# A change to a kernel

A Trainium2 kernel in raw Bass. Each change is traced through the code before it is run; then its result is given, and at the end why.

## The inputs

The reference program's inputs, by name, type and shape:

~~~text
x: float32 [3125, 64]
src: int32 [53125]
dst: int32 [53125]
edge_attr_64: float32 [53125, 64]
L0_gnn_W: float32 [64, 64]
L1_gnn_W_msg: float32 [2, 192, 128]
L1_gnn_b_msg: float32 [2, 128]
L1_gnn_W_ih: float32 [2, 128, 192]
L1_gnn_W_hh: float32 [2, 64, 192]
L1_gnn_b_ih: float32 [2, 192]
L1_gnn_b_hh: float32 [2, 192]
~~~

## The kernel

This version passes the check below. Parts that the changes do not touch are left out, as marked.

~~~python
from contextlib import ExitStack
import concourse.bass as bass
from concourse import mybir
N, H, E = 3125, 64, 53125
P = 125
NB = N // P
EC = E // P
GD, WIN = 5, 128
NG = N // GD
SD, SC = 25, 4
NS = N // SD
SWIN = SC * 128
XMAX2 = float(2 ** 30)
LO = 2048.0
EPS = 1e-5
TILE = 4 * P
NT = 7
STEP = 2 * P
ITS = N // STEP
SG, SS, SU = STEP // GD, STEP // SD, 13
LG, LS, LU = SG // 2, SS // 2, 7
BATCHES = tuple((8 * i, 8 if i < 5 else 10) for i in range(6))
UCREDIT = 6
BR = 35
PARTS = ((0, 16), (16, 24), (24, NB))
SS_SP = 8
UBANK = (0, 1, 2, 3, 6)
KW = 126
def blocks_of(t):
    return range(4 * t, min(4 * t + 4, NB))
class Chain:
    def __init__(self, eng, sem, base=0):
        self.eng, self.sem, self.n, self.base = eng, sem, 0, base
    def add(self, ins):
        self.n += 1
        ins.then_inc(self.sem, 1)
    def wait(self):
        self.eng.wait_ge(self.sem, self.base + self.n)
    def done(self, ins):
        self.add(ins)
        self.wait()
def build(nc, x, src, dst, e, w0, w_msg, b_msg, w_ih, w_hh, b_ih, b_hh, out):
    f32, f16, bf16, i32 = mybir.dt.float32, mybir.dt.float16, mybir.dt.bfloat16, mybir.dt.int32
    ALU, ACT = mybir.AluOpType, mybir.ActivationFunctionType
    ctx = ExitStack()
    with ctx:
        def sb(name, shape, dt=f32):
            return ctx.enter_context(nc.sbuf_tensor(name, shape, dt))
        def sem(name):
            return ctx.enter_context(nc.semaphore(name))
        big = sb("big", [128, (NB * N + 1) // 2])
        HE = sb("HE", [128, N])
# ... lines 53 to 55 left out
        rnode = sb("rnode", [128, NB])
        X0 = sb("X0", [128, NB, H])
# ... lines 58 to 69 left out
        def carve(base):
            at = [0]
            def take(n, dt=f32):
                words = n if dt in (f32, i32) else (n + 1) // 2
                piece = base[:, at[0]:at[0] + words]
                at[0] += words
                assert at[0] <= base.shape[1], at[0]
                return piece if dt == f32 else piece.bitcast(dt)[:, 0:n]
            return take
        take = carve(work)
# ... lines 80 to 86 left out
        one_hi = [t(m * KW, bf16).rearrange("p (g k) -> p g k", g=m) for t, m in ((more, 8), (more, 8), (take, 10))]
        one_e_flat = take(SS * SC * SD)
        one_e = one_e_flat.rearrange("p (c s d) -> p s c d", s=SS, c=SC)
        xparts = take(NB * 2 * H, f16).rearrange("p (b f) -> p b f", b=NB)
        ering = take(SS * SC * H).rearrange("p (s c f) -> p s c f", s=SS, c=SC)
        gsum = more(STEP)
        estart_i = more(NS, i32)
        take = carve(work)
        parts = [take(NB * 2 * H, f16).rearrange("p (b f) -> p b f", b=NB) for _ in range(2)]
        H1 = take(NB * H).rearrange("p (b f) -> p b f", b=NB)
        agg = [take(TILE) for _ in range(2)]
        rz = take(4 * 2 * H).rearrange("p (b f) -> p b f", b=4)
        cand = take(4 * H).rearrange("p (b f) -> p b f", b=4)
        rest = take(4 * H).rearrange("p (b f) -> p b f", b=4)
        bst = take(6 * 4).rearrange("p (b s) -> p b s", b=4)
        rdiag = take(TILE).rearrange("p (b c) -> p b c", c=P)
        take = carve(big)
        dst_i = take(EC + 1, i32)
        src_i = take(EC, i32)
        dst_f, src_f = take(EC + 1), take(EC)
        q5, hi_f, tmp_f, key = take(EC), take(EC), take(EC), take(EC)
        last_start = take(6)
        thr = take(6)
        gbase = take(NG)
        sbase = take(NS)
# ... lines 112 to 121 left out
        ok_e = take(SC * NS).rearrange("p (s c) -> p s c", c=SC)
        xsq = take(NB * H).rearrange("p (b f) -> p b f", b=NB)
        same, step1 = take(EC), take(EC)
        stats, bad, bad1 = take(5), take(5), take(1)
# ... lines 126 to 147 left out
        PS = ctx.enter_context(nc.psum_tensor("PS", [128, 8, 512], f32))
        def bank(b, cols=512, rows=128, n=1):
            return PS[0:rows, b, 0:cols] if n == 1 else PS[0:rows, b:b + n, 0:cols]
        one_eb = one_e_flat.bitcast(bf16).rearrange("p (c n t) -> p c n t", c=SC, t=2)
        W_LOADS = 16 * (2 + 2 * 6)
        key_dram = nc.dram_tensor("key_scratch", [E], f32).ap()
        h_dram = nc.dram_tensor("h_scratch", [N, H], f32).ap()
# ... lines 155 to 170 left out
        unit_ready, unit_free = sem("unit_ready"), sem("unit_free")
        esum_ready, esum_free = sem("esum_ready"), sem("esum_free")
        e_in = [sem(f"e_in{i}") for i in range(SS)]
        e_used = sem("e_used")
        estart_ready = sem("estart_ready")
        parts_ready = sem("parts_ready")
        sweep_ready, agg_ready = sem("sweep_ready"), sem("agg_ready")
        gates_ready, gates_free = sem("gates_ready"), sem("gates_free")
        var_ready, std_ready = sem("var_ready"), sem("std_ready")
        rz_ready, cand_ready, tanh_ready = sem("rz_ready"), sem("cand_ready"), sem("tanh_ready")
        h_ready, rest_ready, rest_used = sem("h_ready"), sem("rest_ready"), sem("rest_used")
        ht_ready, he_ready = sem("ht_ready"), sem("he_ready")
        xhigh_ready, xrest_ready, x_whole = sem("xhigh_ready"), sem("xrest_ready"), sem("x_whole")
        rdiag_ready, gvar_ready, gstd_ready = sem("rdiag_ready"), sem("gvar_ready"), sem("gstd_ready")
        gsum_ready, gsum_copied, gcn_ready, gcn_used = sem("gsum_ready"), sem("gsum_copied"), sem("gcn_ready"), sem("gcn_used")
        gback_ready, gback_used = sem("gback_ready"), sem("gback_used")
        spread_ready, rdeg_ready, emean_ready = sem("spread_ready"), sem("rdeg_ready"), sem("emean_ready")
        idx_ok, estage_in = sem("idx_ok"), sem("estage_in")
        cand_used, w0t_ready = sem("cand_used"), sem("w0t_ready")
        y_ready, out_done = sem("y_ready"), sem("out_done")
        gen_c, stage_in, gone_ready, gused = sem("gen_c"), sem("stage_in"), sem("gone_ready"), sem("gused")
        pass_zeroed, pass_done, sums_ready = sem("pass_zeroed"), sem("pass_done"), sem("sums_ready")
        gz_ready, hstore, idx_set, neg_ready = sem("gz_ready"), sem("hstore"), sem("idx_set"), sem("neg_ready")
        block = ctx.enter_context(nc.Block())
        @block.sync
        def _(sp):
            sp.dma_start(dst_i[0:P, 0:EC], dst.rearrange("(p c) -> p c", c=EC)).then_inc(dst_in, 16)
            sp.wait_ge(consts, 1)
            sp.dma_start(dst_i[0:P - 1, EC:EC + 1], dst[EC:E].rearrange("(p c) -> p c", c=EC)[:, 0:1],
                         allow_slow_non_contiguous=True).then_inc(dst_in, 16)
            sp.dma_start(src_i[0:P, :], src.rearrange("(p c) -> p c", c=EC)).then_inc(src_in, 16)
            sp.dma_start(X0[0:P, :, :], x.rearrange("(b p) f -> p b f", p=P)).then_inc(x_in, 16)
            sp.wait_ge(key_ready, 1)
            sp.dma_start(key_dram.rearrange("(p c) -> p c", c=EC), key[0:P, :]).then_inc(key_out, 16)
            def load_windows(it, first, end, wait):
                for k in range(first, end, 4):
                    here = range(k, min(k + 4, end))
                    _, starts = nc.values_load_multi_w_load_instructions(
                        estart_i[0:1, bass.ds(it * SS + k, len(here))], engines=[mybir.EngineType.SP],
                        min_val=0, max_val=E - SWIN)
                    for s, at in zip(here, starts):
                        if wait:
                            sp.wait_ge(e_used, it * SS + (s + 1 - SS))
                        sp.dma_start(ering[:, s, :, :],
                                     e[bass.ds(at, SWIN), :].rearrange("(p c) f -> p c f", c=SC)
                                     ).then_inc(e_in[s], 16)
            def usual():
                sp.wait_ge(estart_ready, 1)
                load_windows(0, 0, SS_SP, False)
                with sp.Fori(1, ITS) as it:
                    load_windows(it, 0, SS_SP, True)
                load_windows(ITS, 0, LS, True)
            def general():
                sp.wait_ge(gz_ready, 2)
                e3 = e.rearrange("(p c) f -> p c f", c=EC)
                with sp.Fori(0, EC) as c:
                    sp.wait_ge(gused, c + (EC + 1))
                    sp.dma_start(stage[0:P, H:2 * H], e3[:, bass.ds(c, 1), :].rearrange("p c f -> p (c f)")
                                 ).then_inc(estage_in, 16)
                for r, hbuf in ((1, X0), (2, H1)):
                    sp.wait_ge(h_ready, NT * r)
                    sp.dma_start(h_dram3, hbuf[0:P, :, :]).then_inc(hstore, 16)
                    sp.wait_ge(hstore, 16 * r)
# ... lines 234 to 244 left out
        def _(pool):
# ... lines 246 to 312 left out
            def load_windows(it, first, end, wait):
                for k in range(first, end, 4):
                    here = range(k, min(k + 4, end))
                    _, starts = nc.values_load_multi_w_load_instructions(
                        estart_i[0:1, bass.ds(it * SS + k, len(here))], engines=[mybir.EngineType.Pool],
                        min_val=0, max_val=E - SWIN)
                    for s, at in zip(here, starts):
                        if wait:
                            pool.wait_ge(e_used, it * SS + (s + 1 - SS))
                        pool.dma_start(ering[:, s, :, :],
                                     e[bass.ds(at, SWIN), :].rearrange("(p c) f -> p c f", c=SC)
                                     ).then_inc(e_in[s], 16)
            def general():
# ... lines 326 to 333 left out
                for r in range(3):
                    if r:
                        pool.wait_ge(hstore, 16 * r)
                    table = x if r == 0 else h_dram
                    with pool.Fori(0, EC) as c:
                        pool.wait_ge(gused, c + ((2 + r) * EC + 1))
                        pool.tensor_copy(idx_now[0:P, :], src_i[0:P, bass.ds(c, 1)]).then_inc(idx_set, 1)
                        pool.wait_ge(idx_set, c + (r * EC + 1))
                        pool.sem_inc(idx_ok, 1)
                        pool.indirect_dma_start(out=stage[0:P, 0:H], out_offset=None, in_=table,
                                                in_offset=bass.IndirectOffsetOnAxis(ap=idx_now[0:P, 0:1], axis=0)
                                                ).then_inc(stage_in, 16)
            pool.wait_ge(flag_ready, 1)
            bad_inputs = pool.value_load(flag[0:1, 0:1], min_val=0, max_val=5)
            with pool.If(bad_inputs == 0):
                pool.wait_ge(xhigh_ready, 1)
                nc.gpsimd.tensor_tensor(X0[0:P, :, :], X0[0:P, :, :], xparts[0:P, :, 0:H], ALU.subtract
                                        ).then_inc(xrest_ready, 1)
                load_windows(0, SS_SP, SS, False)
                pool.wait_ge(parts_ready, 1)
                nc.gpsimd.tensor_tensor(X0[0:P, :, :], X0[0:P, :, :], xparts[0:P, :, 0:H], ALU.add
                                        ).then_inc(x_whole, 1)
                with pool.Fori(1, ITS) as it:
                    load_windows(it, SS_SP, SS, True)
                for t in range(NT):
                    cols = slice(TILE * t, TILE * t + len(blocks_of(t)) * P)
                    pool.wait_ge(rdeg_ready, t + 1)
                    nc.gpsimd.tensor_tensor(HE[H:128, cols], HE[H:128, cols], rdeg[H:128, cols], ALU.mult
                                            ).then_inc(emean_ready, 1)
            with pool.Else():
                general()
        @block.vector
        def _(dve):
            ch = Chain(dve, dve_c)
            v = nc.vector
            MAGIC = 12582912.0
            dve.wait_ge(dst_in, 32)
            ch.done(v.tensor_copy(dst_f[0:P, :], dst_i[0:P, :]))
            dve.wait_ge(consts, 25)
            v.tensor_scalar(diag[0:P, 0:P], ident[0:P, 0:P], dst_f[0:P, 0:1], None, ALU.mult).then_inc(first_diag, 1)
            ch.done(v.tensor_scalar(q5[0:P, :], dst_f[0:P, 0:EC], 0.2, -0.4, ALU.mult, ALU.add))
            ch.done(v.tensor_scalar(q5[0:P, :], q5[0:P, :], MAGIC, -MAGIC, ALU.add, ALU.add))
            dve.wait_ge(first_row, 1)
# ... lines 377 to 388 left out
            ch.done(v.scalar_tensor_tensor(tmp_f[0:P, :], q5[0:P, :], float(NB * GD - GD), tmp_f[0:P, :], ALU.mult, ALU.add))
            v.scalar_tensor_tensor(key[0:P, :], tmp_f[0:P, :], 128.0, src_f[0:P, :], ALU.mult, ALU.add).then_inc(key_ready, 1)
            for k in range(2):
                dve.wait_ge(found[k], 3 * 16)
# ... lines 393 to 438 left out
            def one_hots(it, i, ng):
                first, size = BATCHES[i]
                m = min(size, ng - first)
                if m <= 0:
                    return
                dve.wait_ge(unit_ready, it * SU + (UCREDIT + (2 * (i - 2) if i > 2 else (-5, -3, 0)[i])))
                for two, codes in ((one_lo[i % 3], lo2), (one_hi[i % 3], hi2)):
                    v.tensor_tensor(
                        two[:, 0:m, 0:KW].rearrange("p g (k t) -> p g k t", t=2),
                        codes[:, bass.ds(it * SG + first, m), :].unsqueeze(2).to_broadcast([128, m, KW // 2, 2]),
                        iota_k[:, 0:KW].rearrange("p (k t) -> p k t", t=2).unsqueeze(1).to_broadcast([128, m, KW // 2, 2]),
                        ALU.is_equal).then_inc(one_ready, 1)
            def one_es(it, ns):
                dve.wait_ge(esum_ready, it + 1)
                for k in range(0, ns, 5):
                    v.tensor_tensor(one_e[:, k:k + 5, :, :],
                                    ecode[:, bass.ds(it * SS + k, 5), :].unsqueeze(3).to_broadcast([128, 5, SC, SD]),
                                    iota_d.unsqueeze(1).unsqueeze(1).to_broadcast([128, 5, SC, SD]),
                                    ALU.is_equal).then_inc(onee_ready, 1)
            def build_step(it, ng, ns):
                for i in range(6):
                    one_hots(it, i, ng)
                    if i == 2:
                        one_es(it, ns)
            def spread(t):
                blks = blocks_of(t)
                if t:
                    dve.wait_ge(spread_ready, t)
                v.tensor_tensor(rdiag[0:P, 0:len(blks), :], ident[0:P, 0:P].unsqueeze(1).to_broadcast([P, len(blks), P]),
                                rnode[0:P, blks[0]:blks[-1] + 1].unsqueeze(2).to_broadcast([P, len(blks), P]),
                                ALU.mult).then_inc(rdiag_ready, 1)
            def mean(S, t, gen):
                if S < NT and not gen:
# ... lines 472 to 482 left out
            def moments(y, t):
                for i, b in enumerate(blocks_of(t)):
                    ch.add(v.bn_stats(bst[0:P, i, :], y[0:P, b, :]))
                ch.wait()
                for i, b in enumerate(blocks_of(t)):
                    ch.add(v.bn_aggr(mv[0:P, b, :], bst[0:P, i, :]))
                ch.wait()
            def normalize(y, blks):
                for b in blks:
                    ch.add(v.tensor_scalar(y[0:P, b, :], y[0:P, b, :], mv[0:P, b, 0:1], rstd[0:P, b:b + 1],
                                           ALU.subtract, ALU.mult))
                ch.wait()
            def hand_over(k, h, t, gen):
                T = NT * k + t
                blks = blocks_of(t)
                sl = slice(blks[0], blks[-1] + 1)
                if gen:
                    dve.sem_inc(h_ready, 1)
                    return
                p = parts[k]
                v.tensor_copy(p[0:P, sl, 0:H], h[0:P, sl, :]).then_inc(h_ready, 1)
                dve.wait_ge(h_ready, T + 1)
                if T >= 1:
                    dve.wait_ge(rest_used, T)
                v.tensor_tensor(rest[0:P, 0:len(blks), :], h[0:P, sl, :], p[0:P, sl, 0:H], ALU.subtract
                                ).then_inc(rest_ready, 1)
            def x_plus_gcn(t):
                blks = blocks_of(t)
                n, sl = len(blks), slice(blks[0], blks[-1] + 1)
                dve.wait_ge(gback_ready, t + 1)
                ch.done(v.tensor_tensor(cand[0:P, 0:n, :], bank(2 + t % 2, n * H, P).rearrange("p (b f) -> p b f", f=H),
                                        rnode[0:P, sl].unsqueeze(2).to_broadcast([P, n, H]), ALU.mult))
                dve.sem_inc(gback_used, 1)
                ch.done(v.tensor_tensor(X0[0:P, sl, :], X0[0:P, sl, :], cand[0:P, 0:n, :], ALU.add))
                moments(X0, t)
                v.tensor_copy(rstd[0:P, sl], mv[0:P, sl, 1]).then_inc(gvar_ready, 1)
            def gcn(t):
                blks = blocks_of(t)
                n, sl = len(blks), slice(blks[0], blks[-1] + 1)
                dve.wait_ge(gates_ready, t + 1)
                v.tensor_tensor(X0[0:P, sl, :], X0[0:P, sl, :],
                                bank(2 + 2 * (t % 2), n * H, P).rearrange("p (b f) -> p b f", f=H), ALU.add
                                ).then_inc(gates_free, 1)
                dve.wait_ge(gates_free, t + 1)
                moments(X0, t)
                v.tensor_copy(rstd[0:P, sl], mv[0:P, sl, 1]).then_inc(var_ready, 1)
                dve.wait_ge(std_ready, t + 1)
                ch.done(v.reciprocal(rstd[0:P, sl], rstd[0:P, sl]))
                normalize(X0, blks)
                hand_over(0, X0, t, True)
            def gru(r, t, gen):
                S, G, blks = NT * (r + gen) + t, NT * r + t, blocks_of(t)
                n, sl = len(blks), slice(blks[0], blks[-1] + 1)
                old = X0 if r == 0 else H1
                gates = bank(2 + 2 * (S % 2), 512, P, 2).rearrange("p a (b f) -> p (a b) f", b=2)
                dve.wait_ge(rz_ready, G + 1)
                ch.done(v.tensor_tensor(cand[0:P, 0:n, :], rz[0:P, 0:n, 0:H], gates[:, 0:n, 3 * H:4 * H], ALU.mult))
                v.tensor_tensor(cand[0:P, 0:n, :], cand[0:P, 0:n, :], gates[:, 0:n, 2 * H:3 * H], ALU.add
                                ).then_inc(gates_free, 1)
                dve.wait_ge(tanh_ready, G + 1)
                ch.done(v.tensor_tensor(H1[0:P, sl, :], old[0:P, sl, :], cand[0:P, 0:n, :], ALU.subtract))
                ch.done(v.tensor_tensor(H1[0:P, sl, :], H1[0:P, sl, :], rz[0:P, 0:n, H:2 * H], ALU.mult))
                v.tensor_tensor(H1[0:P, sl, :], H1[0:P, sl, :], cand[0:P, 0:n, :], ALU.add).then_inc(cand_used, 1)
                dve.wait_ge(cand_used, G + 1)
                if r == 1:
                    ch.done(v.tensor_tensor(H1[0:P, sl, :], H1[0:P, sl, :], X0[0:P, sl, :], ALU.add))
            def rounds(gen):
                if gen:
                    for t in range(NT):
                        mean(t, t, gen)
                        gcn(t)
                for r in range(2):
                    if gen:
                        neg_h(r)
                        general_pass(3 + r)
                    mean(NT * (r + gen), 0, gen)
                    for t in range(NT):
                        if r == 0 and t + 1 < NT and not gen:
                            spread(t + 1)
                        gru(r, t, gen)
                        if t + 1 < NT:
                            mean(NT * (r + gen) + t + 1, t + 1, gen)
                        if r == 0:
                            hand_over(1, H1, t, gen)
                            continue
                        moments(H1, t)
                        if t == 5:
                            last_norm(0, gen)
                        if t in (3, 5, 6):
                            first, end = PARTS[(3, 5, 6).index(t)]
                            v.tensor_copy(rstd[0:P, first:end], mv[0:P, first:end, 1]).then_inc(var_ready, 1)
                last_norm(1, gen)
                last_norm(2, gen)
            def last_norm(k, gen):
                first, end = PARTS[k]
                dve.wait_ge(std_ready, k + 1 + (NT if gen else 0))
                ch.done(v.reciprocal(rstd[0:P, first:end], rstd[0:P, first:end]))
                normalize(H1, range(first, end))
                dve.sem_inc(y_ready, 1)
            def usual():
                with dve.Fori(0, ITS) as it:
                    build_step(it, SG, SS)
                build_step(ITS, LG, LS)
                dve.wait_ge(gcn_used, ITS)
                ch.done(v.reciprocal(rnode[0:P, 0:NB - 1], rnode[0:P, 0:NB - 1]))
                dve.wait_ge(unit_ready, UCREDIT + SU * ITS + LU)
                dve.wait_ge(esum_ready, ITS + 2)
                dve.wait_ge(x_whole, 1)
                x_plus_gcn(0)
                for t in range(NT):
                    if t + 2 == NT:
                        dve.wait_ge(gcn_used, ITS + 1)
                        ch.done(v.reciprocal(rnode[0:P, NB - 1:NB], rnode[0:P, NB - 1:NB]))
                    if t + 1 < NT:
                        x_plus_gcn(t + 1)
                    sl = slice(blocks_of(t)[0], blocks_of(t)[-1] + 1)
                    dve.wait_ge(gstd_ready, t + 1)
                    ch.done(v.reciprocal(rstd[0:P, sl], rstd[0:P, sl]))
                    normalize(X0, blocks_of(t))
                    hand_over(0, X0, t, False)
                    if t == 4:
                        spread(0)
                rounds(False)
            def general_pass(q):
                with dve.Fori(0, EC) as c:
                    dve.wait_ge(gused, c + (q * EC + 1))
                    v.tensor_scalar(one_n[0:P, :], iota_n[0:P, :], dst_f[0:P, bass.ds(c, 1)], None, ALU.is_equal
                                    ).then_inc(gone_ready, 1)
                dve.wait_ge(pass_done, q + 1)
                for t in range(NT):
                    w = len(blocks_of(t)) * P
                    ch.add(v.tensor_copy(sums[:, TILE * t:TILE * t + w], bank(t, w)))
                ch.wait()
                dve.sem_inc(sums_ready, 1)
            def neg_h(r):
                dve.wait_ge(he_ready, NT * (r + 1))
                ch.done(v.tensor_tensor(hneg[0:H, :], maskm1[0:H, :], HE[0:H, :], ALU.mult))
                v.tensor_copy(hneg[H:H + 1, :], maskm1[H:H + 1, :]).then_inc(neg_ready, 1)
            def general():
# ... lines 622 to 646 left out
        def _(act):
# ... lines 648 to 658 left out
            for r in range(2):
                act.activation(bm3[r], bm_in[r].to_broadcast([128, 3]), ACT.Copy).then_inc(act_c, 1)
                act.wait_ge(wt_ready, r + 1)
                act.activation(wmt[r], bank(6 + r, 4 * H), ACT.Copy).then_inc(wt_copied, 1)
            for r in range(2):
                act.wait_ge(wp_ready, r + 1)
                act.activation(bias_f[32 * r:32 * r + 3, :], bank(5)[32 * r:32 * r + 3, 0:4 * H], ACT.Copy).then_inc(bias_ready, 1)
                act.activation(w_he[r][:, 0:3 * H], bank(4, 3 * H), ACT.Copy)
                act.activation(w_he[r][0:H, 3 * H:4 * H], wh_in[r][0:H, 2 * H:3 * H], ACT.Copy)
                act.activation(w_ag[r][:, :], bank(7, 3 * H), ACT.Copy, scale=loscale[:, 0:1]).then_inc(w_done, 1)
            act.wait_ge(w0t_ready, 1)
            act.activation(w0t[:, :], bank(6, H), ACT.Copy, scale=loscale[:, 0:1]).then_inc(w_done, 1)
            act.wait_ge(lo_ready, 1)
            act.activation(lo2, lo_i.unsqueeze(2).to_broadcast([128, NG, 2]), ACT.Copy).then_inc(lo2_done, 1)
            def unit(it, u, n):
                act.wait_ge(unit_ready, it * SU + (u + 1 + UCREDIT))
                act.activation(
                    A3[:, :, bass.ds(it * STEP + 20 * u, n * GD)].rearrange("p s (g d) -> p s g d", g=n),
                    bank(UBANK[u % 5], n * P).rearrange("p (g s d) -> p s g d", g=n, d=GD), ACT.Copy
                ).then_inc(unit_free, 1)
            def edge_sums(it, ns):
                act.wait_ge(esum_ready, it + 2)
                act.activation(HE[H:128, bass.ds(it * STEP, ns * SD)], PS[H:128, 5, 0:ns * SD], ACT.Copy
                               ).then_inc(esum_free, 1)
            def gcn_sums(i, nb):
                act.wait_ge(gsum_ready, i + 1)
                act.activation(gsum[:, 0:nb * P], bank(7, nb * P), ACT.Copy).then_inc(gsum_copied, 1)
            def gcn_out(i, nb):
                act.wait_ge(gcn_ready, i + 1)
                act.activation(HE[0:H, bass.ds(i * STEP, nb * P)], bank(4, nb * P, H), ACT.Copy)
                act.activation(rnode[0:P, bass.ds(i * 2, nb)], bank(4)[0:P, STEP:STEP + nb], ACT.Copy).then_inc(gcn_used, 1)
            def build_step(it, units, ng, ns, prev):
                for u in range(units):
                    if u == 6 and prev:
                        gcn_sums(it - 1, 2)
                    if u == 9 and prev:
                        gcn_out(it - 1, 2)
                    unit(it, u, min(4, ng - 4 * u))
                if units == 7:
                    gcn_out(it - 1, 2)
                edge_sums(it, ns)
            def hand_over(k, t, gen):
                T, blks = NT * k + t, blocks_of(t)
                n, w, sl = len(blks), len(blks) * P, slice(blks[0], blks[-1] + 1)
                if not gen:
                    act.wait_ge(rest_ready, T + 1)
                    a.activation(parts[k][0:P, sl, H:2 * H], rest[0:P, 0:n, :], ACT.Copy,
                                 scale=LO).then_inc(rest_used, 1)
                act.wait_ge(ht_ready, T + 1)
                a.activation(HE[0:H, TILE * t:TILE * t + w], bank(6, w, H), ACT.Copy).then_inc(he_ready, 1)
            def rounds(gen):
                def spread(t):
                    w = len(blocks_of(t)) * P
                    act.wait_ge(spread_ready, t + 1)
                    a.activation(rdeg[:, TILE * t:TILE * t + w], bank(7, w), ACT.Copy).then_inc(rdeg_ready, 1)
                def std(t, var, done):
                    sl = slice(blocks_of(t)[0], blocks_of(t)[-1] + 1)
                    act.wait_ge(var, t + 1)
                    a.activation(rstd[0:P, sl], rstd[0:P, sl], ACT.Sqrt, bias=eps_col[0:P, 0:1]).then_inc(done, 1)
                def last_std(k):
                    first, end = PARTS[k]
                    act.wait_ge(var_ready, k + 1 + (NT if gen else 0))
                    a.activation(rstd[0:P, first:end], rstd[0:P, first:end], ACT.Sqrt, bias=eps_col[0:P, 0:1]
                                 ).then_inc(std_ready, 1)
                if not gen:
                    std(0, gvar_ready, gstd_ready)
                for t in range(NT):
                    if gen:
                        std(t, var_ready, std_ready)
                    elif t + 1 < NT:
                        std(t + 1, gvar_ready, gstd_ready)
                    hand_over(0, t, gen)
                    if t == 4 and not gen:
                        spread(0)
                for r in range(2):
                    for t in range(NT):
                        S, G, n = NT * (r + gen) + t, NT * r + t, len(blocks_of(t))
                        gates = bank(2 + 2 * (S % 2), 512, P, 2).rearrange("p a (b f) -> p (a b) f", b=2)
                        if r == 0 and t + 1 < NT and not gen:
                            spread(t + 1)
                        act.wait_ge(gates_ready, S + 1)
                        if G > 0:
                            act.wait_ge(cand_used, G)
                        a.activation(rz[0:P, 0:n, :], gates[:, 0:n, 0:2 * H], ACT.Sigmoid).then_inc(rz_ready, 1)
                        act.wait_ge(gates_free, S + 1)
                        a.activation(cand[0:P, 0:n, :], cand[0:P, 0:n, :], ACT.Tanh).then_inc(tanh_ready, 1)
                        if r == 0:
                            hand_over(1, t, gen)
                        if r == 1 and t == 4:
                            last_std(0)
                last_std(1)
                last_std(2)
            def usual():
                act.activation(xparts[0:P, :, 0:H], X0[0:P, :, :], ACT.Copy).then_inc(xhigh_ready, 1)
                act.sem_inc(unit_free, 5)
                act.sem_inc(esum_free, 1)
                build_step(0, SU, SG, SS, False)
                act.wait_ge(xrest_ready, 1)
                act.activation(xparts[0:P, :, H:2 * H], X0[0:P, :, :], ACT.Copy, scale=LO).then_inc(parts_ready, 1)
                with act.Fori(1, ITS) as it:
                    build_step(it, SU, SG, SS, True)
                build_step(ITS, LU, LG, LS, True)
                gcn_sums(ITS, 1)
                gcn_out(ITS, 1)
                rounds(False)
            act.wait_ge(flag_ready, 1)
            bad_inputs = act.value_load(flag[0:1, 0:1], min_val=0, max_val=5)
            with act.If(bad_inputs == 0):
                usual()
            with act.Else():
                rounds(True)
        @block.tensor
        def _(pe):
            mm = nc.tensor.matmul
            pe.wait_ge(first_diag, 1)
            mm(bank(0, P, P), ones[0:P, 0:P], diag[0:P, 0:P], start=True, stop=True).then_inc(first_row, 1)
            pe.wait_ge(w_in, W_LOADS)
            for r in range(2):
                for k, c in enumerate((0, 2, 1, 1)):
                    ins = nc.tensor.transpose(bank(6 + r, 4 * H)[:, k * H:(k + 1) * H], wm_in[r][0:H, c, :],
                                              ident[0:H, 0:H])
# ... lines 780 to 782 left out
            for r in range(2):
                if r:
                    pe.wait_ge(w_done, 1)
                rows = slice(32 * r, 32 * r + 3)
                rz_cols, n_cols = slice(0, 2 * H), slice(2 * H, 3 * H)
                mm(bank(4)[:, rz_cols], wmt[r][:, 0:2 * H], wi_in[r][:, rz_cols], start=True, stop=False)
                mm(bank(4)[:, rz_cols], ident[0:H, :], wh_in[r][0:H, rz_cols], start=False, stop=True)
# ... lines 790 to 811 left out
            def adjacency(it, i, ng):
# ... lines 813 to 817 left out
                for g in range(first, first + m):
                    u, k = g // 4, g % 4
                    if k == 0:
                        pe.wait_ge(unit_free, it * SU + (5 + (u - 4 if u > 4 else u - 2 if u < 3 else u - 7)))
                    ins = mm(bank(UBANK[u % 5])[:, k * P:k * P + P], one_lo[i % 3][:, g - first, :],
                             one_hi[i % 3][:, g - first, 0:P], start=True, stop=True)
                    if k == 3 or g == ng - 1:
                        ins.then_inc(unit_ready, 1)
            def edge_features(it, k):
                pe.wait_ge(onee_ready, it * 2 + (k // 5 + 1))
                for s in range(k, k + 5):
                    pe.wait_ge(e_in[s], it * 16 + 16)
                    for c in range(SC):
                        ins = mm(PS[H:128, 5, s * SD:(s + 1) * SD], ering[:, s, c, :], one_e[:, s, c, :],
                                 start=(c == 0), stop=(c == SC - 1))
                    ins.then_inc(e_used, 1)
            def gcn_sweep(i, w, first, last):
                for s in range(first, last):
                    ins = mm(bank(7, w), xparts[0:P, s, :], A3[0:P, s, bass.ds(i * STEP, w)],
                             start=(s == 0), stop=(s == NB - 1))
                if last == NB:
                    ins.then_inc(gsum_ready, 1)
            def gcn_dense(i, nb):
                pe.wait_ge(gsum_copied, i + 1)
                mm(bank(4, nb * P, H), w0t[:, :], gsum[:, 0:nb * P], start=True, stop=True).then_inc(gcn_ready, 1)
            def degrees(it, nb, prev):
                if prev:
                    pe.wait_ge(gcn_used, it)
                for b in range(nb):
                    for c in range(SC):
                        ins = mm(bank(4)[0:P, STEP + b:STEP + b + 1], one_eb[:, c, b * P:(b + 1) * P, 1],
                                 onesb[:, 0:1], start=(c == 0), stop=(c == SC - 1))
                ins.then_inc(esum_ready, 1)
            def build_step(it, ng, ns, prev):
                adjacency(it, 0, ng)
                adjacency(it, 1, ng)
                if prev:
                    pe.wait_ge(unit_free, it * SU + 5)
                    gcn_sweep(it - 1, STEP, 0, 13)
                adjacency(it, 2, ng)
                if prev:
                    gcn_sweep(it - 1, STEP, 13, NB)
                adjacency(it, 3, ng)
                pe.wait_ge(esum_free, it + 1)
                edge_features(it, 0)
                if prev:
                    gcn_dense(it - 1, 2)
                adjacency(it, 4, ng)
                if ns > 5:
                    edge_features(it, 5)
                adjacency(it, 5, ng)
                degrees(it, ns // 5, prev)
            def sweep(S, t, first, last):
                w = len(blocks_of(t)) * P
                if first == 0 and S >= 2:
                    pe.wait_ge(agg_ready, S - 1)
                for s in range(first, last):
                    if t == 0 and s % 4 == 0:
                        pe.wait_ge(h_ready, S + s // 4 + 1)
                        pe.wait_ge(rest_used, S + s // 4 + 1)
                    ins = mm(bank(S % 2, w), parts[S // NT][0:P, s, :], A3[0:P, s, TILE * t:TILE * t + w],
                             start=(s == 0), stop=(s == NB - 1))
                if last == NB:
                    ins.then_inc(sweep_ready, 1)
            def gcn_back(t):
                if t >= 2:
                    pe.wait_ge(gback_used, t - 1)
                pe.wait_ge(gcn_used, ITS if t < NT - 1 else ITS + 1)
                for i, b in enumerate(blocks_of(t)):
                    ins = nc.tensor.transpose(bank(2 + t % 2)[0:P, i * H:(i + 1) * H], HE[0:H, b * P:(b + 1) * P],
                                              ident[0:H, 0:H])
                ins.then_inc(gback_ready, 1)
            def spread(t):
                w = len(blocks_of(t)) * P
                pe.wait_ge(rdiag_ready, t + 1)
                if t:
                    pe.wait_ge(rdeg_ready, t)
                mm(bank(7, w), ones[0:P, :], rdiag[0:P, 0:w // P, :].rearrange("p b c -> p (b c)"),
                   start=True, stop=True).then_inc(spread_ready, 1)
            def dense(S, t, r, gen):
# ... lines 898 to 900 left out
                if r >= 0:
                    pe.wait_ge(he_ready, NT * r + t + 1)
                if r == 0 and not gen:
                    pe.wait_ge(emean_ready, t + 1)
                for i, b in enumerate(blocks_of(t)):
                    mean = agg[S % 2][:, i * P:(i + 1) * P]
                    own = HE[:, b * P:(b + 1) * P]
# ... lines 908 to 911 left out
                    lo = (i % 2) * 4 * H
                    mm(PS[0:P, at, lo:lo + 4 * H], own, w_he[r][:, :], start=True, stop=False)
                    mm(PS[0:P, at, lo:lo + 3 * H], mean, w_ag[r][:, :], start=False, stop=False)
                    if gen:
                        mm(PS[0:P, at, lo:lo + 4 * H], hneg[0:H + 1, b * P:(b + 1) * P], w_gen[r][0:H + 1, :],
                           start=False, stop=False)
                    ins = mm(PS[0:P, at, lo:lo + 4 * H], onesb[32 * r:32 * r + 3, 0:P], bias3[32 * r:32 * r + 3, :], start=False, stop=True)
                ins.then_inc(gates_ready, 1)
            def transposed(k, t):
                T, h = NT * k + t, (X0, H1)[k]
                pe.wait_ge(h_ready, T + 1)
                if T >= 1:
                    pe.wait_ge(he_ready, T)
                for i, b in enumerate(blocks_of(t)):
                    ins = nc.tensor.transpose(bank(6, 512, H)[:, i * P:(i + 1) * P], h[0:P, b, :], ident[0:P, 0:P])
                ins.then_inc(ht_ready, 1)
            def rounds(gen):
                if gen:
                    for rnd in range(3):
                        general_pass(2 + rnd)
                        for t in range(NT):
                            dense(NT * rnd + t, t, rnd - 1, gen)
                            if rnd < 2:
                                transposed(rnd, t)
                    return
                gcn_back(0)
                gcn_back(1)
                gcn_sweep(ITS, P, 0, NB)
                gcn_dense(ITS, 1)
                for t in range(NT):
                    transposed(0, t)
                    if t + 2 < NT:
                        gcn_back(t + 2)
                    for S in range(2):
                        sweep(S, S, 4 * t, min(4 * t + 4, NB))
                    if t == 4:
                        spread(0)
                for S in range(1, 2 * NT):
                    r, t = S // NT, S % NT
                    if S > 1:
                        sweep(S, t, 0, 10)
                    if 2 <= S < NT + 2:
                        transposed(1, S - 2)
                    if S < NT:
                        spread(S)
                    dense(S - 1, (S - 1) % NT, (S - 1) // NT, gen)
                    if S > 1:
                        sweep(S, t, 10, NB)
                dense(2 * NT - 1, NT - 1, 1, gen)
            def usual():
                pe.sem_inc(unit_ready, UCREDIT)
                pe.sem_inc(esum_ready, 1)
                build_step(0, SG, SS, False)
                pe.wait_ge(parts_ready, 1)
                with pe.Fori(1, ITS) as it:
                    build_step(it, SG, SS, True)
                build_step(ITS, LG, LS, True)
                pe.wait_ge(unit_free, 5 + SU * ITS + LU)
                pe.wait_ge(esum_free, ITS + 2)
                rounds(False)
            def general_pass(q):
                if q:
                    pe.wait_ge(sums_ready, q)
                if q > 2:
                    pe.wait_ge(he_ready, NT * (q - 2))
                    pe.wait_ge(gates_free, NT * (q - 2))
                    pe.wait_ge(neg_ready, 2 + q - 2)
                if q == 0:
                    pe.wait_ge(pass_zeroed, 2)
                tiles = [(t, len(blocks_of(t)) * P) for t in range(NT)]
                for t, w in tiles:
                    mm(bank(t, w), zero_st[0:P, :], iota_n[0:P, TILE * t:TILE * t + w], start=True, stop=False)
                with pe.Fori(0, EC) as c:
                    pe.wait_ge(gone_ready, c + (q * EC + 1))
                    if q == 1:
                        pe.wait_ge(estage_in, c * 16 + 16)
                    if q >= 2:
                        pe.wait_ge(stage_in, c * 16 + ((q - 2) * EC + 1) * 16)
                    for t, w in tiles:
                        ins = mm(bank(t, w), stage[0:P, :], one_n[0:P, TILE * t:TILE * t + w], start=False, stop=False)
                    ins.then_inc(gused, 1)
                for t, w in tiles:
                    ins = mm(bank(t, w), zero_st[0:P, :], iota_n[0:P, TILE * t:TILE * t + w], start=False, stop=True)
                ins.then_inc(pass_done, 1)
            def general():
                pe.wait_ge(gen_c, 2)
                for r in range(2):
                    mm(bank(r, 3 * H, H + 1), wg_l[r], wi_in[r], start=True, stop=True).then_inc(gen_c, 1)
                pe.wait_ge(neg_ready, 2)
                pe.wait_ge(gz_ready, 1)
                pe.sem_inc(gused, 1)
                general_pass(0)
                general_pass(1)
                rounds(True)
# ... lines 1006 to 1013 left out
_INS = ["x", "src", "dst", "edge_attr_64", "L0_gnn_W", "L1_gnn_W_msg", "L1_gnn_b_msg", "L1_gnn_W_ih", "L1_gnn_W_hh",
        "L1_gnn_b_ih", "L1_gnn_b_hh"]
def kernel(**inputs):
# ... lines 1017 to 1021 left out
    for name in _INS:
        a = np.ascontiguousarray(inputs[name])
        arrays[f"in_{name}"] = a
        args.append(nc.dram_tensor(f"in_{name}", a.shape, mybir.dt.from_np(a.dtype), kind="ExternalInput").ap())
    out = nc.dram_tensor("out_0", (N, H), mybir.dt.float32, kind="ExternalOutput").ap()
# ... lines 1027 to 1030 left out
~~~

## The check

Each version is built for the chip and then run in the instruction-level simulator with its race detector on. The run must end, and the outputs must be finite and agree with the reference within bounds. A version can fail by a data race, a semaphore race, a deadlock, NaN or inf, wrong values, a read of memory that it has not written, or a refusal by the build. The simulator fills memory that was never written with NaN and refuses most reads of bytes that still belong to an earlier tile. The race detector takes semaphore waits and drains, with what follows from them, as order. Queue order serves between TensorE's matmuls and transposes, except in the row-tile case below; on another engine it does not order a compute instruction's write after an earlier compute instruction's read, whatever the distance. It also counts as data races, when nothing orders them, two engines on one PSUM bank and 32-partition quadrant, reads included; two matmuls from different row tiles of one tiling mode into one bank and quadrant; and two Pool instructions in which different Q7 cores both read or both write the same 16 partitions, the cores being counted from each operand's start partition. A wait on an engine's compute instruction covers its earlier compute instructions. Most reads of SBUF or PSUM bytes last written under another tensor's name are refused, padding included.

## Change 1, to the kernel above

~~~diff
--- before.py
+++ after.py
@@ -96,6 +96,8 @@
         H1 = take(NB * H).rearrange("p (b f) -> p b f", b=NB)
         agg = [take(TILE) for _ in range(2)]
         rz = take(4 * 2 * H).rearrange("p (b f) -> p b f", b=4)
+        gout = [rz.rearrange("p b f -> p (b f)")[:, k * 4 * H:(k + 1) * 4 * H].rearrange("p (b f) -> p b f", b=4)
+                for k in range(2)]
         cand = take(4 * H).rearrange("p (b f) -> p b f", b=4)
         rest = take(4 * H).rearrange("p (b f) -> p b f", b=4)
         bst = take(6 * 4).rearrange("p (b s) -> p b s", b=4)
@@ -183,7 +185,8 @@
         xhigh_ready, xrest_ready, x_whole = sem("xhigh_ready"), sem("xrest_ready"), sem("x_whole")
         rdiag_ready, gvar_ready, gstd_ready = sem("rdiag_ready"), sem("gvar_ready"), sem("gstd_ready")
         gsum_ready, gsum_copied, gcn_ready, gcn_used = sem("gsum_ready"), sem("gsum_copied"), sem("gcn_ready"), sem("gcn_used")
-        gback_ready, gback_used = sem("gback_ready"), sem("gback_used")
+        gback_ready, gscaled, gadded = sem("gback_ready"), sem("gscaled"), sem("gadded")
+        rn_ready, normed = sem("rn_ready"), sem("normed")
         spread_ready, rdeg_ready, emean_ready = sem("spread_ready"), sem("rdeg_ready"), sem("emean_ready")
         idx_ok, estage_in = sem("idx_ok"), sem("estage_in")
         cand_used, w0t_ready = sem("cand_used"), sem("w0t_ready")
@@ -353,8 +356,15 @@
                 pool.wait_ge(parts_ready, 1)
                 nc.gpsimd.tensor_tensor(X0[0:P, :, :], X0[0:P, :, :], xparts[0:P, :, 0:H], ALU.add
                                         ).then_inc(x_whole, 1)
+                pool.wait_ge(x_whole, 1)
                 with pool.Fori(1, ITS) as it:
                     load_windows(it, SS_SP, SS, True)
+                for t in range(NT):
+                    blks = blocks_of(t)
+                    sl = slice(blks[0], blks[-1] + 1)
+                    pool.wait_ge(gscaled, t + 1)
+                    nc.gpsimd.tensor_tensor(X0[0:P, sl, :], X0[0:P, sl, :], gout[t % 2][0:P, 0:len(blks), :], ALU.add
+                                            ).then_inc(gadded, 1)
                 for t in range(NT):
                     cols = slice(TILE * t, TILE * t + len(blocks_of(t)) * P)
                     pool.wait_ge(rdeg_ready, t + 1)
@@ -506,16 +516,19 @@
                     dve.wait_ge(rest_used, T)
                 v.tensor_tensor(rest[0:P, 0:len(blks), :], h[0:P, sl, :], p[0:P, sl, 0:H], ALU.subtract
                                 ).then_inc(rest_ready, 1)
-            def x_plus_gcn(t):
-                blks = blocks_of(t)
-                n, sl = len(blks), slice(blks[0], blks[-1] + 1)
-                dve.wait_ge(gback_ready, t + 1)
-                ch.done(v.tensor_tensor(cand[0:P, 0:n, :], bank(2 + t % 2, n * H, P).rearrange("p (b f) -> p b f", f=H),
-                                        rnode[0:P, sl].unsqueeze(2).to_broadcast([P, n, H]), ALU.mult))
-                dve.sem_inc(gback_used, 1)
-                ch.done(v.tensor_tensor(X0[0:P, sl, :], X0[0:P, sl, :], cand[0:P, 0:n, :], ALU.add))
+            def gcn_stats(t):
+                sl = slice(blocks_of(t)[0], blocks_of(t)[-1] + 1)
+                dve.wait_ge(gadded, t + 1)
                 moments(X0, t)
                 v.tensor_copy(rstd[0:P, sl], mv[0:P, sl, 1]).then_inc(gvar_ready, 1)
+            def gcn_rest(t):
+                blks = blocks_of(t)
+                sl = slice(blks[0], blks[-1] + 1)
+                dve.wait_ge(h_ready, t + 1)
+                if t >= 1:
+                    dve.wait_ge(rest_used, t)
+                v.tensor_tensor(rest[0:P, 0:len(blks), :], X0[0:P, sl, :], parts[0][0:P, sl, 0:H], ALU.subtract
+                                ).then_inc(rest_ready, 1)
             def gcn(t):
                 blks = blocks_of(t)
                 n, sl = len(blks), slice(blks[0], blks[-1] + 1)
@@ -584,24 +597,28 @@
                     build_step(it, SG, SS)
                 build_step(ITS, LG, LS)
                 dve.wait_ge(gcn_used, ITS)
-                ch.done(v.reciprocal(rnode[0:P, 0:NB - 1], rnode[0:P, 0:NB - 1]))
+                v.reciprocal(rnode[0:P, 0:NB - 1], rnode[0:P, 0:NB - 1]).then_inc(rn_ready, 1)
                 dve.wait_ge(unit_ready, UCREDIT + SU * ITS + LU)
                 dve.wait_ge(esum_ready, ITS + 2)
-                dve.wait_ge(x_whole, 1)
-                x_plus_gcn(0)
+                gcn_stats(0)
+                gcn_stats(1)
                 for t in range(NT):
-                    if t + 2 == NT:
-                        dve.wait_ge(gcn_used, ITS + 1)
-                        ch.done(v.reciprocal(rnode[0:P, NB - 1:NB], rnode[0:P, NB - 1:NB]))
-                    if t + 1 < NT:
-                        x_plus_gcn(t + 1)
                     sl = slice(blocks_of(t)[0], blocks_of(t)[-1] + 1)
                     dve.wait_ge(gstd_ready, t + 1)
                     ch.done(v.reciprocal(rstd[0:P, sl], rstd[0:P, sl]))
                     normalize(X0, blocks_of(t))
-                    hand_over(0, X0, t, False)
+                    dve.sem_inc(normed, 1)
+                    if t == 3:
+                        dve.wait_ge(gcn_used, ITS + 1)
+                        v.reciprocal(rnode[0:P, NB - 1:NB], rnode[0:P, NB - 1:NB]).then_inc(rn_ready, 1)
+                    if t + 2 < NT:
+                        gcn_stats(t + 2)
+                    if t >= 1:
+                        gcn_rest(t - 1)
                     if t == 4:
+                        dve.wait_ge(rn_ready, 2)
                         spread(0)
+                gcn_rest(NT - 1)
                 rounds(False)
             def general_pass(q):
                 with dve.Fori(0, EC) as c:
@@ -715,21 +732,45 @@
                     sl = slice(blocks_of(t)[0], blocks_of(t)[-1] + 1)
                     act.wait_ge(var, t + 1)
                     a.activation(rstd[0:P, sl], rstd[0:P, sl], ACT.Sqrt, bias=eps_col[0:P, 0:1]).then_inc(done, 1)
+                def scale(t):
+                    act.wait_ge(gback_ready, t + 1)
+                    if t >= 2:
+                        act.wait_ge(gadded, t - 1)
+                    act.wait_ge(rn_ready, 1 if t < NT - 1 else 2)
+                    for i, b in enumerate(blocks_of(t)):
+                        ins = a.activation(gout[t % 2][0:P, i, :], bank(2 + t % 2)[0:P, i * H:(i + 1) * H], ACT.Copy,
+                                           scale=rnode[0:P, b:b + 1])
+                    ins.then_inc(gscaled, 1)
                 def last_std(k):
                     first, end = PARTS[k]
                     act.wait_ge(var_ready, k + 1 + (NT if gen else 0))
                     a.activation(rstd[0:P, first:end], rstd[0:P, first:end], ACT.Sqrt, bias=eps_col[0:P, 0:1]
                                  ).then_inc(std_ready, 1)
-                if not gen:
+                if gen:
+                    for t in range(NT):
+                        std(t, var_ready, std_ready)
+                        hand_over(0, t, gen)
+                else:
+                    act.wait_ge(esum_ready, ITS + 2)
+                    scale(0)
+                    scale(1)
                     std(0, gvar_ready, gstd_ready)
-                for t in range(NT):
-                    if gen:
-                        std(t, var_ready, std_ready)
-                    elif t + 1 < NT:
-                        std(t + 1, gvar_ready, gstd_ready)
-                    hand_over(0, t, gen)
-                    if t == 4 and not gen:
-                        spread(0)
+                    gcn_sums(ITS, 1)
+                    gcn_out(ITS, 1)
+                    std(1, gvar_ready, gstd_ready)
+                    for t in range(NT):
+                        if t + 2 < NT:
+                            scale(t + 2)
+                        sl = slice(blocks_of(t)[0], blocks_of(t)[-1] + 1)
+                        act.wait_ge(normed, t + 1)
+                        a.activation(parts[0][0:P, sl, 0:H], X0[0:P, sl, :], ACT.Copy).then_inc(h_ready, 1)
+                        if t + 2 < NT:
+                            std(t + 2, gvar_ready, gstd_ready)
+                        if t >= 1:
+                            hand_over(0, t - 1, gen)
+                        if t == 5:
+                            spread(0)
+                    hand_over(0, NT - 1, gen)
                 for r in range(2):
                     for t in range(NT):
                         S, G, n = NT * (r + gen) + t, NT * r + t, len(blocks_of(t))
@@ -758,8 +799,6 @@
                 with act.Fori(1, ITS) as it:
                     build_step(it, SU, SG, SS, True)
                 build_step(ITS, LU, LG, LS, True)
-                gcn_sums(ITS, 1)
-                gcn_out(ITS, 1)
                 rounds(False)
             act.wait_ge(flag_ready, 1)
             bad_inputs = act.value_load(flag[0:1, 0:1], min_val=0, max_val=5)
@@ -881,7 +920,7 @@
                     ins.then_inc(sweep_ready, 1)
             def gcn_back(t):
                 if t >= 2:
-                    pe.wait_ge(gback_used, t - 1)
+                    pe.wait_ge(gscaled, t - 1)
                 pe.wait_ge(gcn_used, ITS if t < NT - 1 else ITS + 1)
                 for i, b in enumerate(blocks_of(t)):
                     ins = nc.tensor.transpose(bank(2 + t % 2)[0:P, i * H:(i + 1) * H], HE[0:H, b * P:(b + 1) * P],
@@ -939,9 +978,9 @@
                 gcn_sweep(ITS, P, 0, NB)
                 gcn_dense(ITS, 1)
                 for t in range(NT):
-                    transposed(0, t)
                     if t + 2 < NT:
                         gcn_back(t + 2)
+                    transposed(0, t)
                     for S in range(2):
                         sweep(S, S, 4 * t, min(4 * t + 4, NB))
                     if t == 4:
~~~

### Trace

1. The hunks in order.
 - `gout`: two [*,4,64] f32 views over the 512 words of `rz`, no new space.
 - Semaphores: `gback_used` goes; `gscaled`, `gadded`, `rn_ready`, `normed` come.
 - Pool: a wait on `x_whole` 1, then seven adds X0 += gout[t % 2] after `gscaled` t+1, incrementing `gadded`.
 - DVE: `x_plus_gcn` goes; `gcn_stats` (waits `gadded`) and `gcn_rest` (waits `h_ready`, `rest_used`) come.
 - DVE `usual`: reciprocals of `rnode` increment `rn_ready`; `normed` after each normalize; `gcn_rest` lags one tile.
 - ACT `rounds`: `scale(t)` reads PSUM bank 2 + t%2 and writes gout; `gcn_sums(ITS)`/`gcn_out(ITS)` move inside; ACT writes `parts[0]` and increments `h_ready`; `hand_over` lags one tile.
 - ACT `usual` loses the two moved calls.
 - PE: `gcn_back` waits `gscaled` t-1; in the loop `gcn_back(t + 2)` moves before `transposed(0, t)`.

2. Sizes. STEP = 250, SG = 50, SS = 10, ITS = 12, LS = 5, NT = 7, and blocks per tile are 4,4,4,4,4,4,1. In the second carve of `work`, parts take words 0..3200, H1 3200..4800, agg 4800..5800, rz 5800..6312, cand from 6312.

3. Does gout clobber first-phase bytes still in use? `scale(0)` is preceded by `act.wait_ge(esum_ready, ITS + 2)`. PE adds 1 at the start and one per `degrees` call, 13 calls, so 14 = ITS+2 is met only after the last step. That covers one_e, ering and the one-hot operands. xparts is still read by `gcn_sweep(ITS, ...)` afterwards; its exact words depend on lines 80 to 86, which are left out. The passing code already wrote cand, the adjacent piece, in the same interval. The overlap with rz cannot be formed from the printed lines, so this remains open.

4. Operand legality of `scale`: ACT reads PSUM and writes f32 SBUF, with a [P,1] scale operand. The Trainium skill's ScalarE page allows per-partition pointer scales. Pool's add has only SBUF operands, as it must, since GpSimd cannot reach PSUM. Nothing refused here.

5. X0 on Pool. Its earlier add increments `x_whole`, and the new `pool.wait_ge(x_whole, 1)` precedes the tile adds. DVE's `moments(X0, t)` waits `gadded` t+1, and covers the whole-X0 add too. Ordered.

6. `rnode`. First reciprocal: DVE waits `gcn_used` ITS = 12, increments `rn_ready` to 1; ACT `scale(0..5)` waits 1. ACT's `gcn_out(ITS, 1)` then writes column 24, outside columns 0..23. At DVE t = 3 comes the wait on 13, and the second reciprocal raises `rn_ready` to 2 for `scale(6)`. Those values agree.

7. Start of the new handshake. PE runs `gcn_back(0)`, `gcn_back(1)`: `gback_ready` = 2. ACT runs `scale(0)`, `scale(1)`: `gscaled` = 2. Pool makes `gadded` = 2. DVE runs `gcn_stats(0)`, `gcn_stats(1)`: `gvar_ready` = 2. ACT runs `std(0)`, then `gcn_sums(ITS, 1)` after PE's `gcn_sweep(ITS, P, 0, NB)`, then `gcn_out(ITS, 1)` after PE's `gcn_dense(ITS, 1)`, then `std(1)`. All of this moves without a circle.

8. First trip, t = 0. PE: `gcn_back(2)` needs `gscaled` 1, met; `gback_ready` = 3. ACT: `scale(2)` needs `gback_ready` 3 and `gadded` 1, both met; `gscaled` = 3. DVE normalizes tile 0 after `gstd_ready` 1 and sets `normed` = 1. ACT copies parts[0] and sets `h_ready` = 1. ACT then runs `std(2)`, which waits `gvar_ready` 3: Pool adds tile 2, DVE runs `gcn_stats(2)` after normalizing tile 0, so it is met. ACT has no hand_over at t = 0 because of `if t >= 1`.

9. PE continues trip 0. `transposed(0, 0)` waits `h_ready` 1 and writes bank 6, giving `ht_ready` = 1. Then `sweep(0, 0, 0, 4)`. Its s = 0 has t == 0, so the waits are
 `pe.wait_ge(h_ready, S + s // 4 + 1)` and `pe.wait_ge(rest_used, S + s // 4 + 1)`,
 that is `h_ready` ≥ 1 and `rest_used` ≥ 1. Who supplies `rest_used` 1, and when?

10. In the printed usual path `rest_used` is incremented only in ACT's `hand_over`: `scale=LO).then_inc(rest_used, 1)`. The call for tile 0 is `hand_over(0, t - 1, gen)` in ACT's trip t = 1. Within that trip the first lines are `if t + 2 < NT: scale(t + 2)`, so ACT meets `scale(3)` before the hand-over.

11. `scale(3)` opens with `act.wait_ge(gback_ready, t + 1)`, meaning `gback_ready` ≥ 4. The count stands at 3 after step 8. The fourth increment is at the end of `gcn_back(3)`, which PE issues as `gcn_back(t + 2)` in its trip t = 1, behind the whole of trip 0, including the `sweep(0, 0, 0, 4)` of step 9.

12. Can either engine step round its wait? PE's wait instruction is in its own program order; `gcn_back(3)` cannot be reached before it. PE can pull weight loads ahead but not an instruction past a semaphore wait of its sequencer. ACT is a strict FIFO and `scale(3)` lies before `hand_over(0, 0)`. So PE waits for `rest_used` = 1 from ACT, and ACT waits for `gback_ready` = 4 from PE: a closed cycle.

13. Is some other source of these counts possible? The only printed `gback_ready` increment is in `gcn_back`. DVE's `gcn_rest(0)` in its t = 1 trip increments `rest_ready`, not `rest_used`. Would DVE reach it? It normalizes tile 1 (`gstd_ready` 2 is met by `std(1)`), sets `normed` 2, then `gcn_stats(3)` waits `gadded` 4, needing Pool's tile 3, needing `gscaled` 4 from the blocked `scale(3)`. DVE therefore stops there too and never issues `gcn_rest(0)`. That puts even `rest_ready` 1 out of reach: a second loop through the same blocked `scale(3)`.

14. Correction to any hope from the reordering in PE: moving `gcn_back(t + 2)` ahead of `transposed` serves trip t's `scale(t + 2)`, yet tile t's rest part only arrives in ACT's trip t + 1, after `scale(t + 3)`. The lag of one tile in the hand-over is not matched on PE.

15. Remaining places. PSUM banks 2 and 3: `gcn_back(2)` rewrites bank 2 after `gscaled` 1, so after the read. gout[0] is rewritten by `scale(2)` after `gadded` 1. rz's later Sigmoid write follows `std(6)`, which follows `gadded` 7. No fault there.

16. Weighing. The cycle between `sweep(0, 0, 0, 4)` and `scale(3)` holds on every schedule where the usual path runs. The xparts overlap of step 3 is merely possible and unseen. The forecast is that the run stops with PE, ACT, DVE and Pool all waiting.

Verdict before the run: it deadlocks (chance of passing: 3 in 100).

### Result

The version deadlocked.

~~~text
DeadlockException: Deadlock detected!
simulate(): machine quiescent with 44 timeline(s) still parked — deadlock:
  core 0 I-1105: parked on SemWait { wait: SyncWait { sync_type: semaphore, id: 178, ant_name: Some("gadded"), wait_mode: sem_ge_imm, wait_value: Some(4), wait_reg: None }, receive_overhead_ns: 7 }
  core 0 I-2520: parked on SemWait { wait: SyncWait { sync_type: semaphore, id: 176, ant_name: Some("gback_ready"), wait_mode: sem_ge_imm, wait_value: Some(4), wait_reg: None }, receive_overhead_ns: 4 }
  core 0 I-3545: parked on SemWait { wait: SyncWait { sync_type: semaphore, id: 163, ant_name: Some("rest_used"), wait_mode: sem_ge_imm, wait_value: Some(1), wait_reg: None }, receive_overhead_ns: 29 }
[cut]
~~~

## Trying a fix

Steps 9 to 13 found this fault. `rest_used` 1 is PE's wait in `sweep(0, 0, 0, 4)`, `gback_ready` 4 is ACT's in `scale(3)`, and `gadded` 4 is DVE's in `gcn_stats(3)`. PE's sweeps need the one-tile lag that ACT's hand-over received.

~~~diff
--- before.py
+++ after.py
@@ -982,8 +982,11 @@
                         gcn_back(t + 2)
                     transposed(0, t)
-                    for S in range(2):
-                        sweep(S, S, 4 * t, min(4 * t + 4, NB))
+                    if t >= 1:
+                        for S in range(2):
+                            sweep(S, S, 4 * t - 4, 4 * t)
                     if t == 4:
                         spread(0)
+                for S in range(2):
+                    sweep(S, S, 4 * NT - 4, NB)
                 for S in range(1, 2 * NT):
                     r, t = S // NT, S % NT
~~~

In PE's trip t, `gcn_back(t + 2)` now precedes every wait on tile t-1's rest part. `scale(t + 2)` and `hand_over(0, t - 1)` can finish, giving `he_ready` t and `rest_used` t. Blocks 0 to 23 are swept in trips 1 to 6 and block 24 afterwards, so start, stop and `sweep_ready` counts stay. The main risk is a race the deadlock hid, chiefly `gout` over first-carve bytes such as `xparts`, whose place is unseen. Chance of passing: 83 in 100.

The patched version passed the check.

The pass confirms that the lag removes the cycle. It cures the fault and keeps every line of change 1. It gives up sweeping tile t's blocks in PE's own trip t, so trip 0 has no sweep to run. By the printed lines, issuing `gcn_back(t + 3)` ahead of the sweeps would be another place to mend, untried. The pass does not show where `xparts` lies, and the patched version was not run on a chip.

## Why change 1 failed

The rule comes from the code: two engines stop for good when each engine's increment sits behind its own wait for the other's increment. Before the change, DVE's `x_plus_gcn` did the scaling, and ACT called `hand_over(0, t, gen)` in the same trip, behind only `std(t + 1)`. That needs `gcn_back(t + 1)`, which PE issues before trip t's sweeps. A chip would hang too (not run): the Trainium skill's page on debugging hangs names unsatisfiable semaphore waits as a cause.

The trace in hindsight. The trace's forecast of a deadlock was right. Steps 9 to 13 decided it and hold, the stop of DVE in step 13 included. Step 14 already named the unmatched lag on PE that the patch supplies. Step 3 left the overlap of `gout` with `xparts` open because the carving lines are left out. The deadlock does not settle it, but the patched version keeps `gout` unchanged and met no refusal or race there. Pool's wait in step 16 is not among the three waits printed.

To carry over. When a change delays one engine's hand-over by a loop trip and puts a new wait before it, check that the increment which the new wait needs is not behind the consumer engine's wait for that hand-over, by running the first two trips of both loops in program order. If it is, issue that increment earlier or delay the consumer's wait.
